# A change to a kernel

A Trainium2 kernel in raw Bass. Each change is traced through the code before it is run; then its result is given, and at the end why.

## The inputs

The reference program's inputs, by name, type and shape:

~~~text
x: float32 [8, 128, 256]
ctx_2048: float32 [8, 128, 256]
mask_BxSxS2_ff0: float32 [8, 128, 128]
mask_BxS2_bk0: bool [8, 128]
g_xattn: float32 [4]
g_ffn: float32 [4]
L0_xattn_ssm_kernel: float32 [16, 256]
L0_xattn_D: float32 [16]
L0_ffn_router_w: float32 [32, 256]
L0_ffn_e_bias: float32 [32]
L0_ffn_W_gate: float32 [32, 256, 128]
L0_ffn_W_up: float32 [32, 256, 128]
L0_ffn_W_down: float32 [32, 128, 256]
L0_ffn_shared_gate: float32 [256, 256]
L0_ffn_shared_up: float32 [256, 256]
L0_ffn_shared_down: float32 [256, 256]
L1_xattn_Wq: float32 [256, 256]
L1_xattn_bq: float32 [256]
L1_xattn_Wkv: float32 [256, 512]
L1_xattn_bkv: float32 [512]
L1_xattn_Wp: float32 [256, 256]
L1_xattn_bp: float32 [256]
L1_ffn_router_w: float32 [16, 256]
L1_ffn_router_bias: float32 [16]
L1_ffn_Wu: float32 [16, 256, 128]
L1_ffn_Wg: float32 [16, 256, 128]
L1_ffn_Wd: float32 [16, 128, 256]
L1_ffn_Su: float32 [1, 256, 256]
L1_ffn_Sg: float32 [1, 256, 256]
L1_ffn_Sd: float32 [1, 256, 256]
L2_xattn_Wq: float32 [256, 256]
L2_xattn_bq: float32 [256]
L2_xattn_Wk: float32 [256, 256]
L2_xattn_bk: float32 [256]
L2_xattn_Wv: float32 [256, 256]
L2_xattn_bv: float32 [256]
L2_ffn_gate_w: float32 [1024, 256]
L2_ffn_gate_b: float32 [1024]
L2_ffn_val_w: float32 [1024, 256]
L2_ffn_val_b: float32 [1024]
L2_ffn_out_w: float32 [256, 1024]
L2_ffn_out_b: float32 [256]
L3_ffn_Wg: float32 [256, 8]
L3_ffn_w1: float32 [8, 256, 1024]
L3_ffn_w2: float32 [8, 1024, 256]
~~~

## The kernel

This version passes the check below. Parts that the changes do not touch are left out, as marked.

~~~python
from contextlib import ExitStack
import concourse.bass as bass
from concourse import mybir
P = 128
NT = 8
T = P * NT
D = 256
DC = D // P
LN_EPS = 1e-5
MAGIC = 12582912.0
F32 = mybir.dt.float32
BF16 = mybir.dt.bfloat16
# ... lines 13 to 20 left out
class Chain:
    def __init__(self, eng, sem):
        self.eng, self.sem, self.n = eng, sem, 0
    def mark(self, ins):
        self.n += 1
        return ins.then_inc(self.sem, 1)
    def wait(self):
        self.eng.wait_ge(self.sem, self.n)
    def step(self, ins):
        self.mark(ins)
        self.wait()
def build(nc, A, out):
    ctx = ExitStack()
    sems = {}
    def sem(name):
        if name not in sems:
            sems[name] = ctx.enter_context(nc.semaphore(name))
        return sems[name]
    def sb(name, shape, dt=F32):
        return ctx.enter_context(nc.sbuf_tensor(name, shape, dt))
    with ctx:
        psum = ctx.enter_context(nc.psum_tensor("psum", [P, 8 * 512], F32))
        bank = [psum[:, i * 512:(i + 1) * 512] for i in range(8)]
# ... lines 44 to 48 left out
        ident = sb("ident", [P, P])
# ... lines 50 to 54 left out
        tg = sb("tg", [P, 8])
# ... lines 56 to 61 left out
        both = sb("both", [P, ARENA + WRING])
        arena = both[:, 0:ARENA]
        wring = both[:, ARENA:ARENA + WRING]
        class Region:
            def __init__(self, buf, size):
                self.buf, self.at, self.size = buf, 0, size
            def f32(self, *shape):
                n = 1
                for s in shape:
                    n *= s
                v = self.buf[:, self.at:self.at + n]
                self.at += n
                assert self.at <= self.size, self.at
                return shaped(v, shape)
# ... lines 76 to 93 left out
        def bcast(ap, axis, n):
            dims = [list(d) for d in ap.ap]
            dims.insert(axis, [0, n])
            return bass.AP(tensor=ap.tensor, offset=ap.offset, ap=dims)
# ... lines 98 to 114 left out
        def ln_begin(dve, seq, k, part):
            some = slice(*ln_parts(k)[part])
# ... lines 117 to 119 left out
        def ln_finish(dve, seq, k, part):
            lo, hi = ln_parts(k)[part]
            some = slice(lo, hi)
# ... lines 123 to 137 left out
        def ln_scalar(act, k, meanwhile=None):
            parts = ln_parts(k)
            for part, (lo, hi) in enumerate(parts):
                act.wait_ge(sem("var_ready"), ln_roots(k) + part + 1)
                nc.scalar.activation(std[:, lo:hi], var_eps[:, lo:hi], ACT.Sqrt).then_inc(sem("std_ready"), 1)
                if len(parts) > 1 and not meanwhile:
                    evacuate_T(act, xnT, sem("xnT_blocks"), sem("xnT_ready"), turned(k), part)
# ... lines 145 to 150 left out
        def evacuate_T(act, dst, blocks, ready, k, only=None):
            for half in range(2) if only is None else (only,):
                for c in range(DC):
                    act.wait_ge(blocks, 4 * k + 2 * half + c + 1)
                    nc.scalar.copy(dst[:, c, half * 512:(half + 1) * 512], bank[2 * half + c][:]).then_inc(ready, 1)
        def transpose_T(pe, src, blocks, before_tile=None, between=None):
            for half in range(2):
                if half and between:
                    between()
                for t in range(4):
                    if before_tile:
                        before_tile(half * 4 + t)
                    for c in range(DC):
                        last = nc.tensor.transpose(bank[2 * half + c][:, t * P:(t + 1) * P],
                                                   src[:, half * 4 + t, c * P:(c + 1) * P], ident[:])
                        if t == 3:
                            last.then_inc(blocks, 1)
# ... lines 168 to 181 left out
        def l0x_sync(sp):
            sp.dma_start(ctok[:], A["ctx"].rearrange("b s d -> s b d")).then_inc(sem("ctx_loaded"), 16)
            sp.dma_start(x[:], A["x"].rearrange("b s d -> s b d")).then_inc(sem("x_loaded"), 16)
# ... lines 185 to 189 left out
        def l0x_scalar(act):
            act.dma_start(gates[:, 0:4], A["g_xattn"].rearrange("(o n) -> o n", o=1).to_broadcast([P, 4])).then_inc(sem("gates_loaded"), 16)
            act.dma_start(gates[:, 4:8], A["g_ffn"].rearrange("(o n) -> o n", o=1).to_broadcast([P, 4])).then_inc(sem("gates_loaded"), 16)
            act.wait_ge(sem("gates_loaded"), 32)
            nc.scalar.activation(tg[:], gates[:], ACT.Tanh).then_inc(sem("tg_ready"), 1)
            evacuate_T(act, cT, sem("cT_blocks"), sem("cT_ready"), 0)
            def copy_cTr():
                for half in range(2):
                    for c in range(DC):
                        act.wait_ge(sem("cTr_blocks"), 2 * half + c + 1)
                        nc.scalar.copy(cTr[:, c, half * 512:(half + 1) * 512], bank[4 + 2 * half + c]).then_inc(sem("cTr_ready"), 1)
            ln_scalar(act, 0, copy_cTr)
        def l0x_gpsimd(pool):
            nc.gpsimd.memset(ident[:], 0.0).then_inc(sem("pool_consts"), 1)
# ... lines 204 to 208 left out
            nc.gpsimd.affine_select(out=ident[:], in_=ident[:], compare_op=ALU.not_equal, fill=1.0, base=0,
                                    pattern=[[-1, P]], channel_multiplier=1).then_inc(sem("ident_ready"), 1)
            nc.gpsimd.affine_select(out=identb[:], in_=identb[:], compare_op=ALU.not_equal, fill=1.0, base=0,
                                    pattern=[[-1, P]], channel_multiplier=1).then_inc(sem("ident_ready"), 1)
            nc.gpsimd.affine_select(out=flip, in_=flip, compare_op=ALU.not_equal, fill=1.0, base=-(P - 1),
                                    pattern=[[1, P]], channel_multiplier=1).then_inc(sem("ident_ready"), 1)
            pool.dma_start(kpad[:, P:P + L], A["ssm"]).then_inc(sem("ssm_loaded"), 16)
            pool.dma_start(dcol[:], A["ssm_d"]).then_inc(sem("ssm_loaded"), 16)
# ... lines 217 to 255 left out
        def l0x_vector(dve, seq):
            ln_vector(dve, seq, 0)
            dve.wait_ge(sem("xnT_ready"), 4)
            for h in range(H0):
# ... lines 260 to 263 left out
                for c in range(DC):
                    q = xnT[:, c, :].rearrange("p (b s) -> p b s", b=NT)[:, :, h * HD0:(h + 1) * HD0]
                    nc.vector.tensor_tensor(prod[:, s, c, :].rearrange("p (b j i) -> p b j i", b=NT, j=HD0),
                                            bank[2 * s + c][:].rearrange("p (b j i) -> p b j i", b=NT, j=HD0),
                                            bcast(q, 2, HD0), ALU.mult).then_inc(sem("prod_ready"), 1)
# ... lines 269 to 274 left out
            for t in range(0, NT, 2):
# ... lines 276 to 278 left out
                dve.wait_ge(sem("conv_out"), t + 2)
                seq.mark(nc.vector.scalar_tensor_tensor(x[:, t:t + 2, :].rearrange("p a d -> p (a d)"),
                                                        bank[4 + t // 2][:], tg[:, 0:1],
                                                        x[:, t:t + 2, :].rearrange("p a d -> p (a d)"),
                                                        ALU.mult, ALU.add))
            seq.wait()
            tile_stats(seq, (NT - 2, NT - 1))
        def added_up(before, **counts):
# ... lines 287 to 299 stand in the diff
                self.rows = rows_buf
                self.rowsT = r.f32(DC, self.slots)
                self.weight = r.f32(NT, E)
                self.sel = r.f32(NT, E)
                self.selb = r.bf16(NT, E)
                self.keep = r.f32(NT, E)
                self.code = r.f32(NT, E)
                self.wkeep = r.f32(NT, E)
                self.code8 = r.f32(NT, 8)
                self.kcode = r.f32(NT, K)
                self.kept = r.f32(NT, K)
                self.slot = r.f32(NT, K)
                self.idx_f = r.f32(NT, K)
                self.match = r.f32(NT, K, E)
                self.kweight = r.f32(NT, K)
                self.gathered = r.f32(8, D)
                self.code_base = sb(f"{name}_code_base", [P, E])
                self.spare = sb(f"{name}_spare", [P, NT, K])
                self.idx_to = sb(f"{name}_idx_to", [P, NT, K], I32)
                self.idx_from = sb(f"{name}_idx_from", [P, NT, K], I32)
            def sem(self, what):
                return sem(f"moe_{what}")
            def wait(self, eng, what, n):
                eng.wait_ge(self.sem(what), n + self.before.get(what, 0))
# ... lines 324 to 328 left out
            def clear_rows(self, sp):
                sp.wait_ge(sem("small_consts"), 1)
                sp.dma_start(self.x_dram[0:self.slots, :].rearrange("(g p) d -> p g d", p=P),
                             bcast(zeros[:], 1, self.blocks)).then_inc(self.sem("cleared"), 16)
            def constants(self, pool):
                nc.gpsimd.iota(self.code_base[:], pattern=[[-self.C, self.E]], base=int(self.BIG), channel_multiplier=0,
                               allow_small_or_imprecise_dtypes=True).then_inc(self.sem("consts"), 1)
                nc.gpsimd.iota(self.spare[:], pattern=[[P, NT], [T, self.K]], base=self.slots, channel_multiplier=1,
                               allow_small_or_imprecise_dtypes=True).then_inc(self.sem("consts"), 1)
            def positions_tensor(self, pe, ps):
                E = self.E
                self.wait(pe, "sel_ready", 1)
                pe.wait_ge(sem("small_consts"), 2)
# ... lines 342 to 347 left out
            def slots_vector(self, dve, seq, ps):
                E, K = self.E, self.K
                pos = ps[:, 0:NT * E].rearrange("p (t e) -> p t e", t=NT)
                self.wait(dve, "pos_ready", 1)
                self.wait(dve, "consts", 2)
                seq.mark(nc.vector.scalar_tensor_tensor(self.keep, pos, float(self.C), self.sel, ALU.is_lt, ALU.mult))
                seq.step(nc.vector.scalar_tensor_tensor(self.code, pos, -1.0, bcast(self.code_base[:], 1, NT), ALU.mult, ALU.add))
                seq.mark(nc.vector.tensor_tensor(self.code, self.code, self.keep, ALU.mult))
                seq.step(nc.vector.tensor_tensor(self.wkeep, self.weight, self.keep, ALU.mult))
                for t in range(NT):
                    seq.mark(nc.vector.max(self.code8[:, t, :], self.code[:, t, :]))
                seq.wait()
                seq.step(nc.vector.tensor_copy(self.kcode, self.code8[:, :, 0:K]))
                seq.mark(nc.vector.tensor_scalar(self.kept, self.kcode, 0.0, None, ALU.is_gt))
                seq.step(nc.vector.tensor_scalar(self.slot, self.kcode, -1.0, self.BIG, ALU.mult, ALU.add))
# ... lines 363 to 369 stand in the diff
                seq.step(nc.vector.tensor_scalar(self.kweight, self.kweight, tg[:, self.gate:self.gate + 1], None, ALU.mult))
            def scatter_gpsimd(self, pool):
                self.wait(pool, "idx_ready", 2)
                self.wait(pool, "cleared", 16)
                for t in range(NT):
                    for k in range(self.K):
                        nc.gpsimd.indirect_dma_start(
                            out=self.x_dram[:, :], out_offset=bass.IndirectOffsetOnAxis(ap=self.idx_to[:, t, k:k + 1], axis=0),
                            in_=xn[:, t, :], in_offset=None).then_inc(self.sem("scattered"), 16)
            def load_rows_sync(self, sp):
# ... lines 380 to 391 stand in the diff
                        for g in range(g0, min(g0 + 4, self.blocks)):
                            last = nc.tensor.transpose(bank[2 + n % 2][:, (g - g0) * P:(g - g0 + 1) * P],
                                                       self.rows[:, g, c * P:(c + 1) * P], ident[:])
                        last.then_inc(self.sem("rowsT_blocks"), 1)
                        n += 1
                self.wait(pe, "rowsT_ready", n)
            def rows_scalar(self, act):
                n = 0
                for g0 in range(0, self.blocks, 4):
                    for c in range(DC):
                        self.wait(act, "rowsT_blocks", n + 1)
                        w = min(4, self.blocks - g0) * P
                        nc.scalar.copy(self.rowsT[:, c, g0 * P:g0 * P + w], bank[2 + n % 2][:, 0:w]).then_inc(self.sem("rowsT_ready"), 1)
# ... lines 405 to 418 left out
            def combine_vector(self, dve, first=0, end=None, seq=None):
                end = end or NT * self.K
                n = first
                for t in range(NT):
                    for k in range(self.K):
                        if not first <= t * self.K + k < end:
                            continue
                        self.wait(dve, f"gathered{n % 8}", 16 * (n // 8 + 1))
                        if k:
                            self.wait(dve, "added", n)
                        nc.vector.scalar_tensor_tensor(x[:, t, :], self.gathered[:, n % 8, :], self.kweight[:, t, k:k + 1],
                                                       x[:, t, :], ALU.mult, ALU.add).then_inc(self.sem("added"), 1)
                        n += 1
                        if seq and k == self.K - 1:
                            self.wait(dve, "added", n)
                            tile_stats(seq, (t,))
                self.wait(dve, "added", n)
        class Dense:
            def __init__(self, name, n, gate, w, loaded, hid, scratch, scale=None, earlier=0, ends=False):
                self.name, self.n, self.gate, self.w, self.loaded = name, n, gate, w, loaded
                self.hid, self.scratch, self.scale, self.earlier = hid, scratch, scale, earlier
                self.ends = ends
            def sem(self, what):
                return sem(f"dense_{what}")
            def wait(self, eng, what, n):
                per_chunk = 4 if what in ("down_done", "x_added") else 2
                eng.wait_ge(self.sem(what), n + per_chunk * self.earlier)
# ... lines 446 to 484 left out
            def vector(self, dve, seq):
                def up(m):
                    for half in range(2):
                        u = 2 * m + half
                        self.wait(dve, "silu_done", u + 1)
                        if m >= 2:
                            self.wait(dve, "down_done", 4 * (m - 2) + 2 * half + 2)
                        nc.vector.tensor_tensor(self.hid[:, m % 2, half * 512:(half + 1) * 512], self.scratch[:, half, :],
                                                bank[2 * half + 1][:], ALU.mult).then_inc(self.sem("h_ready"), 1)
                def down(m):
                    for v in range(4 * m, 4 * m + 4):
                        t = 2 * (v % 4)
                        if self.ends and m == self.n - 1 and t:
                            self.wait(dve, "x_added", v)
                            tile_stats(seq, (t - 2, t - 1))
                        self.wait(dve, "down_done", v + 1)
                        if v >= 4:
                            self.wait(dve, "x_added", v - 3)
                        if self.scale is None:
                            nc.vector.scalar_tensor_tensor(x[:, t:t + 2, :].rearrange("p a d -> p (a d)"), bank[4 + v % 4][:],
                                                           tg[:, self.gate:self.gate + 1],
                                                           x[:, t:t + 2, :].rearrange("p a d -> p (a d)"),
                                                           ALU.mult, ALU.add).then_inc(self.sem("x_added"), 1)
                        else:
                            for i in range(2):
                                ins = nc.vector.scalar_tensor_tensor(x[:, t + i, :], bank[4 + v % 4][:, i * D:(i + 1) * D],
                                                                     self.scale(m, t + i), x[:, t + i, :], ALU.mult, ALU.add)
                                if i == 0:
                                    seq.mark(ins)
                            seq.wait()
                            ins.then_inc(self.sem("x_added"), 1)
# ... lines 516 to 524 left out
        onesf = sb("onesf", [P, P])
# ... lines 526 to 528 left out
        before = sb("before", [P, P], BF16)
# ... lines 530 to 532 left out
        E0, K0, C0, NG0, TOPG = 32, 4, 40, 8, 3
# ... lines 534 to 544 left out
        mval = r.f32(NT, E0 + 8)
        mtop = r.f32(NT, 8)
        mrep = r.f32(NT, E0 + 8)
        wsum = r.f32(NT)
        sh_hid = r.f32(2, T)
        sh_scr = r.f32(2, 512)
        exp_x = r.f32(4, DC, C0)
        exp_s = r.f32(2, P)
        exp_h = r.f32(2, P)
# ... lines 554 to 559 stand in the diff
        shared0 = Dense("shared0", 2, 4, lambda m: SH0[:, m, :], dense_small_loaded, sh_hid, sh_scr)
        def l0f_sync(sp):
            sp.dma_start(rw0[:], A["l0_router"].rearrange("(c p) e -> p c e", p=P)).then_inc(sem("small_loaded"), 16)
            sp.dma_start(ebias[:], A["l0_ebias"].rearrange("(o n) -> o n", o=1).to_broadcast([P, E0])).then_inc(sem("small_loaded"), 16)
            sp.dma_start(SH0[:], A["l0_shared"].rearrange("m p n -> p m n")).then_inc(sem("small_loaded"), 16)
            moe0.clear_rows(sp)
            for s in range(RING0):
                sp.dma_start(w0[:, s, :], A["l0_experts"][s]).then_inc(sem(f"ring_loaded{s}"), 16)
        def l0f_sync2(sp):
            moe0.load_rows_sync(sp)
            with sp.Fori(1, E0 // RING0) as it:
                for s in range(RING0):
                    sp.wait_ge(sem("block_down_done"), (it - 1) * RING0 + s + 1)
                    sp.dma_start(w0[:, s, :], A["l0_experts"][bass.ds(it * RING0 + s, 1)].rearrange("o p n -> p (o n)"))\
                      .then_inc(sem(f"ring_loaded{s}"), 16)
        def l0f_gpsimd(pool):
            nc.gpsimd.memset(zeros[:], 0.0).then_inc(sem("small_consts"), 1)
            nc.gpsimd.affine_select(out=before[:], in_=onesb[:], compare_op=ALU.is_ge, fill=0.0, base=-1,
                                    pattern=[[1, P]], channel_multiplier=-1).then_inc(sem("small_consts"), 1)
            moe0.constants(pool)
            nc.gpsimd.memset(bp2[:], 0.0).then_inc(sem("small_consts"), 1)
            nc.gpsimd.memset(bv4[:], 0.0).then_inc(sem("small_consts"), 1)
            nc.gpsimd.memset(onesf[:], 1.0).then_inc(sem("small_consts"), 1)
            pool.wait_ge(sem("small_consts"), 5)
            nc.gpsimd.affine_select(out=first_row[:], in_=onesf[:], compare_op=ALU.is_ge, fill=0.0, base=0,
                                    pattern=[[0, P]], channel_multiplier=-1).then_inc(sem("small_consts"), 1)
# ... lines 586 to 588 left out
        def l0f_tensor(pe):
# ... lines 590 to 603 left out
            with pe.Fori(0, E0 // RING0) as it:
                def up(s):
                    e = it * RING0 + s
                    pe.wait_ge(sem(f"ring_loaded{s}"), (it + 1) * 16)
                    pe.wait_ge(sem("exp_x_ready"), e + 1)
                    if s >= 2:
                        pe.wait_ge(sem("block_h_ready"), e - 1)
                    w = w0[:, s, 0:2 * DC * P].rearrange("p (j c n) -> p j c n", j=2, c=DC)
                    for c in range(DC):
                        last = nc.tensor.matmul(bank[s % 2][0:C0, 0:2 * P].rearrange("p (j n) -> p j n", j=2), exp_x[:, s % 4, c, :],
                                                w[:, :, c, :], start=(c == 0), stop=(c == DC - 1))
                    last.then_inc(sem("block_up_done"), 1)
                def turn(s):
# ... lines 617 to 620 left out
                    nc.tensor.transpose(bank[4 + s % 2][:, 0:P], exp_h[:, s % 2, :], ident[:]).then_inc(sem("block_h_turned"), 1)
                def down(s):
                    e = it * RING0 + s
                    pe.wait_ge(sem("block_hT_ready"), e + 1)
                    if s >= 2:
                        pe.wait_ge(sem("block_y_ready"), e - 1)
                    nc.tensor.matmul(bank[2 + s % 2][0:C0, 0:D], exp_hT[:, s % 2, :], w0[:, s, 2 * DC * P:2 * DC * P + D],
                                     start=True, stop=True).then_inc(sem("block_down_done"), 1)
# ... lines 629 to 635 left out
                pe.wait_ge(sem("block_y_ready"), it * RING0 + RING0)
        def l0f_scalar(act):
            ln_scalar(act, 1)
            act.wait_ge(sem("router0_done"), 1)
            nc.scalar.activation(scores0.rearrange("p t e -> p (t e)"), bank[4][:, 0:NT * E0], ACT.Sigmoid).then_inc(sem("scores0_ready"), 1)
# ... lines 641 to 643 left out
            with act.Fori(0, E0 // RING0) as it:
# ... lines 645 to 655 left out
                act.wait_ge(sem("block_y_ready"), it * RING0 + RING0)
                act.dma_start(moe0.y_dram[bass.ds(it * RING0 * C0, RING0 * C0), :].rearrange("(e c) d -> c e d", c=C0),
                              y0[0:C0, bass.ds(it * RING0, RING0), :]).then_inc(moe0.sem("y_stored"), 16)
        def l0f_vector(dve, seq):
# ... lines 660 to 692 left out
            moe0.wait(dve, "rowsT_ready", (moe0.blocks + 3) // 4 * DC)
            with dve.Fori(0, E0 // RING0) as it:
                def slots(s):
                    nc.vector.tensor_copy(exp_x[:, s % 4], moe0.rowsT[:, :, bass.ds((it * RING0 + s) * C0, C0)]).then_inc(sem("exp_x_ready"), 1)
# ... lines 697 to 747 left out
        rv.at = RING0 * 768
# ... lines 749 to 760 left out
        r.at = overlay
# ... lines 762 to 783 left out
            sp.wait_ge(sem("small_consts"), 4)
# ... lines 785 to 793 left out
        def l1x_gpsimd(pool):
            nc.gpsimd.memset(minus_base[:], -HALF_BASE).then_inc(sem("small_consts"), 1)
            nc.gpsimd.memset(identh[:], 0.0).then_inc(sem("small_consts"), 1)
            pool.wait_ge(sem("small_consts"), 8)
            nc.gpsimd.affine_select(out=identh[:], in_=identh[:], compare_op=ALU.not_equal, fill=1.0, base=0,
                                    pattern=[[-1, P]], channel_multiplier=1).then_inc(sem("small_consts"), 1)
            nc.gpsimd.iota(block_no[:], pattern=[[1, NB3]], base=0, channel_multiplier=0,
                           allow_small_or_imprecise_dtypes=True).then_inc(sem("small_consts"), 1)
# ... lines 802 to 908 left out
            pe.wait_ge(sem("small_consts"), 9)
# ... lines 910 to 917 left out
            pe.wait_ge(sem("small_consts"), 6)
# ... lines 919 to 985 left out
        def take2(dve, seq, j, dst, first, n, banks=4):
# ... lines 987 to 1004 left out
        def combine0_vector(dve, seq):
            k3 = kf2.rearrange("p t (h d) -> p (t h) d", h=H2)
            ka = ka2.rearrange("p t h r -> p (t h) r")
            def part(i):
# ... lines 1009 to 1029 left out
        def l1x_vector(dve, seq):
            ln_vector(dve, seq, 2)
            for half in range(2):
                four, some = slice(4 * half, 4 * half + 4), slice(4 * half * H2, (4 * half + 4) * H2)
# ... lines 1034 to 1052 left out
            def scale_out(g):
                dve.wait_ge(sem("e2_ready"), GH2 * NT * (g + 1))
                some = slice(g * GH2, (g + 1) * GH2)
# ... lines 1056 to 1122 left out
        at = r.at
# ... lines 1124 to 1155 left out
        class Grouped:
            PARTS = ((0, 3), (3, 15), (15, NB3))
            def __init__(self, earlier):
                self.before = earlier.totals()
                self.x_dram = nc.dram_tensor("grouped_x_dram", [NB3 * P, D], F32)
                self.y_dram = nc.dram_tensor("grouped_y_dram", [NB3 * P, D], F32)
            def sem(self, what):
                return sem(f"moe_{what}")
            def wait(self, eng, what, n):
                eng.wait_ge(self.sem(what), n + self.before.get(what, 0))
# ... lines 1166 to 1169 left out
        moe3 = Grouped(moe0)
# ... lines 1171 to 1176 left out
        def l1f_sync2(sp):
# ... lines 1178 to 1180 left out
            for n in range(H2 * NT):
                if not turned_by_tensor(n):
                    l1x_turn_sync(sp, n)
                if n % 8 == 3:
                    some = slice(n // 8 * 2, min(n // 8 * 2 + 2, NB3))
# ... lines 1186 to 1197 left out
        def l1f_tensor(pe):
# ... lines 1199 to 1233 left out
            def up(b):
                moe3.wait(pe, "rowsT_ready", b + 1)
                if b >= 2:
                    block_wait(pe, "h_ready", b - 1)
                w = w3[:, bass.ds(starts[b], WN3)][:, 0:2 * D].rearrange("p (j c n) -> p j c n", j=2, c=DC)
                for c in range(DC):
                    last = nc.tensor.matmul(bank[b % 2][:, 0:2 * P].rearrange("p (j n) -> p j n", j=2), xT3[:, b % 4, c, :],
                                            w[:, :, c, :], start=(c == 0), stop=(c == DC - 1))
                last.then_inc(sem("block_up_done"), 1)
# ... lines 1243 to 1247 left out
            def down(b):
                block_wait(pe, "hT_ready", b + 1)
                if b >= 2:
                    block_wait(pe, "y_ready", b - 1)
                w = w3[:, bass.ds(starts[b], WN3)][:, 2 * D:3 * D]
                nc.tensor.matmul(bank[6 + b % 2][:, 0:D], hT3[:, b % 2, :], w, start=True, stop=True).then_inc(sem("block_down_done"), 1)
# ... lines 1254 to 1319 left out
            dve.wait_ge(sem("small_consts"), 10)
# ... lines 1321 to 1379 left out
        r.at = 19 * 1024
# ... lines 1381 to 1403 left out
        class Attention:
            def __init__(self, name, gate, q, k, v, earlier):
                self.name, self.gate, self.q, self.k, self.v, self.earlier = name, gate, q, k, v, earlier
            def sem(self, what):
                return sem(f"attn_{what}")
            def wait(self, eng, what, n):
                per_run = NT if what in ("p_ready", "out_done") else 2
                eng.wait_ge(self.sem(what), n + per_run * self.earlier)
# ... lines 1412 to 1429 left out
            def scalar(self, act):
# ... lines 1431 to 1434 left out
                for i in range(2):
                    self.wait(act, "p_blocks", i + 1)
                    nc.scalar.copy(pT4[:, 4 * i:4 * i + 4, :].rearrange("p b q -> p (b q)"), bank[6 + i]).then_inc(self.sem("pT_ready"), 1)
# ... lines 1438 to 1469 left out
        def l2x_sync2(sp):
            shared0.wait(sp, "down_done", 8)
            for j, name in enumerate(("l2_wq", "l2_wk", "l2_wv")):
                sp.dma_start(wx4[:, j], A[name].rearrange("(c p) n -> p c n", p=P)).then_inc(sem("l2x_loaded"), 16)
# ... lines 1474 to 1497 left out
        def l2x_scalar(act):
# ... lines 1499 to 1506 left out
            for b in range(4):
                act.wait_ge(sem("v4_done"), b + 1)
                nc.scalar.copy(v4[:, 2 * b:2 * b + 2, :].rearrange("p t d -> p (t d)"), bank[b]).then_inc(sem("v4_ready"), 1)
# ... lines 1510 to 1522 left out
        r.at = 14 * 1024
# ... lines 1524 to 1535 left out
        r.at = 10 * 1024
# ... lines 1537 to 1546 left out
        def l2f_bias_sync(sp):
            for j in range(2):
                sp.dma_start(bias5[:, j, :], A[("l2_gate_b", "l2_val_b")[j]].rearrange("(p n) -> p n", p=P)).then_inc(sem("l2f_bias_loaded"), 16)
        def l2f_sync(sp):
# ... lines 1551 to 1553 left out
            sp.dma_start(bout5, A["l2_out_b"].rearrange("(o n) -> o n", o=1).to_broadcast([P, D])).then_inc(sem("l2f_bias_loaded"), 16)
            sp.wait_ge(sem("l2f_bias_loaded"), 16 * 6)
            for j in range(2):
                for a in range(PARTS5):
                    row = ROWS5 * j + PARTS5 * a
                    sp.dma_start(biasT5[row:row + PARTS5, j, :], bias5_dram[:, j, :]).then_inc(sem("l2f_bias_loaded"), 16)
        BIAS5_LOADS = 16 * 12
        def split3(seq, part, left, src):
            seq.step(nc.vector.tensor_copy(part(0), src))
            seq.step(nc.vector.tensor_tensor(left, src, part(0), ALU.subtract))
            seq.step(nc.vector.tensor_copy(part(1), left))
            seq.step(nc.vector.tensor_tensor(left, left, part(1), ALU.subtract))
            return nc.vector.tensor_copy(part(2), left)
        def bias5_vector(dve, seq):
            dve.wait_ge(sem("l2f_bias_loaded"), 32)
            split3(seq, lambda i: bias5_parts[:, i], bias5_left[:], bias5[:]).then_inc(sem("bias5_split"), 1)
        def l2f_sync2(sp):
# ... lines 1571 to 1580 stand in the diff
        def wsum_tensor(pe):
            pe.wait_ge(sem("wabs_done"), 3)
            pe.wait_ge(sem("small_consts"), 6)
            block_wait(pe, "h_ready", NB3)
            nc.tensor.matmul(bank[0][:, 0:3], onesf[:], wabs5[:], start=True, stop=True).then_inc(sem("wsum_done"), 1)
        def ternary_vector(dve, seq):
            dve.wait_ge(sem("gam5_ready"), 1)
            for j in range(3):
                seq.mark(nc.vector.tensor_scalar(w5[:, j, :], w5[:, j, :], igam5[:, j:j + 1], 1.0, ALU.mult, ALU.min))
# ... lines 1590 to 1595 left out
        def l2f_tensor(pe):
# ... lines 1597 to 1609 left out
            def up(t):
                for j in range(2):
                    if t:
                        pe.wait_ge(sem(("silu5_ready", "h5_made")[j]), t)
                    for half in range(2):
                        cols = slice(half * 512, (half + 1) * 512)
                        nc.tensor.matmul(bank[2 * j + half], invT5[:, t * P:(t + 1) * P], biasT5[:, j, cols],
                                         start=True, stop=False)
                        for c in range(DC):
                            last = nc.tensor.matmul(bank[2 * j + half], xqT5[:, c, t * P:(t + 1) * P],
                                                    w5q[:, j, c * HID + half * 512:c * HID + (half + 1) * 512],
                                                    start=False, stop=(c == DC - 1))
                    last.then_inc(sem("up5_done"), 1)
# ... lines 1623 to 1629 left out
            def down(t):
                pe.wait_ge(sem("hqT5_ready"), t + 1)
                if t == 0:
                    pe.wait_ge(sem("w5q_ready"), 3)
                if t >= 2:
                    pe.wait_ge(sem("y5_ready"), t - 1)
                for c in range(HC):
                    last = nc.tensor.matmul(bank[6 + t % 2][:, 0:D], hqT5[:, t % 2, c * P:(c + 1) * P],
                                            w5q[:, 2, c * D:(c + 1) * D], start=(c == 0), stop=(c == HC - 1))
                last.then_inc(sem("down5_done"), 1)
# ... lines 1640 to 1646 left out
        def l2f_scalar(act):
            ln_scalar(act, 5)
            for n in range(2):
                act.wait_ge(sem("xqT5_blocks"), n + 1)
                nc.scalar.copy(xqT5[:, :, n * 512:(n + 1) * 512], bf(n).rearrange("p (c t) -> p c t", c=DC)).then_inc(sem("xqT5_ready"), 1)
            act.wait_ge(sem("xqT5_blocks"), 3)
            act.wait_ge(sem("bias5_split"), 3)
            nc.scalar.copy(invT5[0:2 * ROWS5, :], bf(2)[0:2 * ROWS5, :]).then_inc(sem("xqT5_ready"), 1)
            for t in range(NT + 2):
# ... lines 1656 to 1660 left out
                if t >= 2:
# ... lines 1662 to 1664 left out
                    nc.scalar.copy(hqT5[:, t % 2, :], bf(4 + t % 2)).then_inc(sem("hqT5_ready"), 1)
# ... lines 1666 to 1674 left out
        def l2f_vector(dve, seq):
# ... lines 1676 to 1695 left out
            nc.vector.tensor_copy(inv5, bcast(inv5_parts.rearrange("p a t j -> p t j a"), 4, PARTS5)).then_inc(sem("xq5_ready"), 1)
# ... lines 1697 to 1750 left out
            ln_vector(dve, seq, 6)
            dve.wait_ge(sem("mask6_steps"), 2)
            seq.step(nc.vector.tensor_reduce(valid6, mask6, AX.X, ALU.max))
            attn6.vector(dve, seq, mask6, off6, valid6)
        E7, K7, C7, FF7 = 8, 2, 320, 1024
        FC7 = FF7 // P
        JT7 = [(0, P), (P, P), (2 * P, C7 - 2 * P)]
        rw7 = sb("rw7", [P, DC, E7])
# ... lines 1759 to 1765 stand in the diff
        total7 = r.f32(NT)
        val7 = r.f32(NT, E7 + 8)
        top7 = r.f32(NT, 8)
# ... lines 1769 to 1774 stand in the diff
            moe7.clear_rows(sp)
# ... lines 1776 to 1824 stand in the diff
            seq.mark(nc.vector.memset(val7[:, :, E7:E7 + 8], NONE))
            seq.step(nc.vector.tensor_copy(val7[:, :, 0:E7], probs7))
            top_mask(seq, val7, top7, rep7, E7, K7, moe7.sel)
# ... lines 1828 to 1858 stand in the diff
        def _(sp):
            l0x_sync(sp)
            l0f_sync(sp)
            l1x_sync(sp)
            l0f_sync2(sp)
            l2f_bias_sync(sp)
            l1f_sync(sp)
            l1f_sync2(sp)
            l2f_sync2(sp)
            l2x_sync(sp)
            l2x_sync2(sp)
# ... lines 1870 to 1880 stand in the diff
            l0f_gpsimd(pool)
            l0f_gpsimd2(pool)
            l1x_gpsimd(pool)
            l1x_rounds_gpsimd(pool)
            l1f_gpsimd(pool)
            l3x_gpsimd(pool)
            l3f_gpsimd(pool)
            l3f_gpsimd2(pool)
# ... lines 1889 to 1919 left out
def kernel(**inputs):
# ... lines 1921 to 1929 left out
    def chunks(w):
        return w.reshape(D, -1, P).transpose(1, 0, 2)
    def packed(a, b, down):
        n = a.shape[0]
        parts = [w.reshape(n, DC, P, P).transpose(0, 2, 1, 3).reshape(n, P, DC * P) for w in (a, b)]
# ... lines 1935 to 1967 left out
~~~

## The check

Each version is built for the chip and then run in the instruction-level simulator with its race detector on. The run must end, and the outputs must be finite and agree with the reference within bounds. A version can fail by a data race, a semaphore race, a deadlock, NaN or inf, wrong values, a read of memory that it has not written, or a refusal by the build. The simulator fills memory that was never written with NaN and refuses most reads of bytes that still belong to an earlier tile. The race detector takes semaphore waits and drains, with what follows from them, as order. Queue order serves between TensorE's matmuls and transposes, except in the row-tile case below; on another engine it does not order a compute instruction's write after an earlier compute instruction's read, whatever the distance. It also counts as data races, when nothing orders them, two engines on one PSUM bank and 32-partition quadrant, reads included; two matmuls from different row tiles of one tiling mode into one bank and quadrant; and two Pool instructions in which different Q7 cores both read or both write the same 16 partitions, the cores being counted from each operand's start partition. A wait on an engine's compute instruction covers its earlier compute instructions. Most reads of SBUF or PSUM bytes last written under another tensor's name are refused, padding included.

## Change 1, to the kernel above

~~~diff
--- before.py
+++ after.py
@@ -287,13 +287,14 @@
             return {what: before.get(what, 0) + n for what, n in counts.items()}
         class Moe:
             BIG = 8192.0
-            def __init__(self, name, E, K, C, gate, rows_buf, r, stores, earlier=None):
+            def __init__(self, name, E, K, C, gate, rows_buf, r, stores, earlier=None, gathered_slots=None):
                 self.name, self.E, self.K, self.C, self.gate = name, E, K, C, gate
                 self.slots = E * C
+                self.gathered_slots = gathered_slots or self.slots
                 self.y_done = 16 * stores
                 self.before = earlier.totals() if earlier else {}
                 self.blocks = self.slots // P
-                self.part = 4 * ((self.blocks + 11) // 12)
+                self.parts = (0, 4, 12, 20) if self.blocks > 12 else (0, 4, 8, self.blocks)
                 assert self.slots % P == 0
                 self.x_dram = nc.dram_tensor(f"{name}_x_dram", [self.slots + K * T, D], F32)
                 self.y_dram = nc.dram_tensor(f"{name}_y_dram", [self.slots, D], F32)
@@ -363,7 +364,16 @@
                 seq.step(nc.vector.tensor_tensor(self.idx_f, self.slot, self.spare[:], ALU.subtract))
                 seq.step(nc.vector.tensor_tensor(self.idx_f, self.idx_f, self.kept, ALU.mult))
                 nc.vector.tensor_tensor(self.idx_to[:], self.idx_f, self.spare[:], ALU.add).then_inc(self.sem("idx_ready"), 1)
+                if self.gathered_slots < self.slots:
+                    seq.step(nc.vector.tensor_scalar(self.kept, self.kcode, self.BIG - self.gathered_slots, None, ALU.is_gt))
                 nc.vector.tensor_tensor(self.idx_from[:], self.slot, self.kept, ALU.mult).then_inc(self.sem("idx_ready"), 1)
+                if self.gathered_slots < self.slots:
+                    own_w, own_code = self.last_weight, self.last_code
+                    e = self.gathered_slots // self.C
+                    seq.mark(nc.vector.tensor_copy(own_code, self.code[:, :, e]))
+                    seq.step(nc.vector.tensor_scalar(own_w, self.wkeep[:, :, e], tg[:, self.gate:self.gate + 1], None, ALU.mult))
+                    nc.vector.tensor_tensor(self.diag, bcast(ident[:], 1, NT), bcast(own_code, 2, P), ALU.mult).then_inc(self.sem("diag_ready"), 1)
+                    seq.step(nc.vector.memset(self.wkeep[:, :, e:e + 1], 0.0))
                 seq.step(nc.vector.tensor_tensor(self.match, bcast(self.code, 2, K), bcast(self.kcode, 3, E), ALU.is_equal))
                 seq.step(nc.vector.tensor_tensor(self.match, self.match, bcast(self.wkeep, 2, K), ALU.mult))
                 seq.step(nc.vector.tensor_reduce(self.kweight, self.match, AX.X, ALU.add))
@@ -380,12 +390,12 @@
                 self.wait(sp, "scattered", 16 * NT * self.K)
                 rows = self.x_dram[0:self.slots, :].rearrange("(g p) d -> p g d", p=P)
                 for n in range(3):
-                    some = slice(self.part * n, min(self.part * (n + 1), self.blocks))
+                    some = slice(self.parts[n], self.parts[n + 1])
                     sp.dma_start(self.rows[:, some, :], rows[:, some, :]).then_inc(self.sem(f"part{n}_loaded"), 16)
             def rows_tensor(self, pe):
                 n = 0
                 for g0 in range(0, self.blocks, 4):
-                    self.wait(pe, f"part{g0 // self.part}_loaded", 16)
+                    self.wait(pe, f"part{sum(g0 >= at for at in self.parts[1:3])}_loaded", 16)
                     for c in range(DC):
                         if n >= 2:
                             self.wait(pe, "rowsT_ready", n - 1)
@@ -554,6 +564,7 @@
         exp_hT = r.f32(2, C0)
         y0 = r.f32(E0, D)
         RING0 = 8
+        RING0_LOADS = 16 * (E0 // RING0)
         w0 = wring[:, 0:RING0 * 768].rearrange("p (s n) -> p s n", s=RING0)
         def dense_small_loaded(pe, m):
             pe.wait_ge(sem("small_loaded"), 16 * 3)
@@ -1571,10 +1582,10 @@
             block_wait(sp, "y_ready", NB3)
             for j, name in enumerate(("l2_gate_w", "l2_val_w", "l2_out_w")):
                 sp.dma_start(w5[:, j, :].rearrange("p (c n) -> p c n", n=HID if j < 2 else D),
-                             A[name].rearrange("(c p) n -> p c n", p=P)).then_inc(sem(f"w5_loaded{j}"), 16)
+                             A[name].rearrange("(c p) n -> p c n", p=P)).then_inc(sem(f"ring_loaded{4 + j}"), 16)
         def wabs_scalar(act):
             for j in range(3):
-                act.wait_ge(sem(f"w5_loaded{j}"), 16)
+                act.wait_ge(sem(f"ring_loaded{4 + j}"), RING0_LOADS + 16)
                 if j:
                     act.wait_ge(sem("wabs_done"), j)
                 nc.scalar.activation(wjunk5, w5[:, j, :], ACT.Abs, accum_out=wabs5[:, j:j + 1]).then_inc(sem("wabs_done"), 1)
@@ -1759,7 +1770,8 @@
         WN7 = DC * FF7 + FC7 * D
         w7 = wring[:, 0:2 * WN7].rearrange("p (s n) -> p s n", s=2)
         r = Region(arena, ARENA)
-        moe7 = Moe("moe7", E7, K7, C7, 7, r.f32(E7 * C7 // P, D), r, 0, earlier=moe3)
+        LAST7 = E7 - 1
+        moe7 = Moe("moe7", E7, K7, C7, 7, r.f32(E7 * C7 // P, D), r, 0, earlier=moe3, gathered_slots=LAST7 * C7)
         probs7 = r.f32(NT, E7)
         shifted7 = r.f32(NT, E7)
         mx7 = r.f32(NT)
@@ -1769,6 +1781,11 @@
         rep7 = r.f32(NT, E7 + 8)
         h7 = r.f32(2, FC7, C7)
         y7 = r.f32(2, 3, D)
+        own7 = r.f32(3, T)
+        moe7.diag = r.f32(NT, P)
+        moe7.last_code = r.f32(NT)
+        moe7.last_weight = r.f32(NT)
+        own7_code = sb("own7_code", [P, 3])
         def l3f_sync(sp):
             sp.wait_ge(sem("small_loaded"), 16 * 5)
             sp.dma_start(rw7[:], A["l3_router"].rearrange("(c p) e -> p c e", p=P)).then_inc(sem("small_loaded"), 16)
@@ -1776,49 +1793,85 @@
         def l3f_sync2(sp):
             sp.wait_ge(sem("down5_done"), NT)
             for i in range(2):
-                sp.dma_start(w7[:, i, :], A["l3_experts"][i]).then_inc(sem(f"w7_loaded{i}"), 16)
+                sp.dma_start(w7[:, i, 0:DC * FF7], A["l3_experts"][i][:, 0:DC * FF7]).then_inc(sem(f"ring_loaded{i}"), 16)
+                sp.dma_start(w7[:, i, DC * FF7:WN7], A["l3_experts"][i][:, DC * FF7:WN7]).then_inc(sem(f"ring_loaded{2 + i}"), 16)
             moe7.load_rows_sync(sp)
-            with sp.Fori(1, E7 // 2) as it:
-                for i in range(2):
-                    sp.wait_ge(sem("down7_done"), (it - 1) * 6 + 3 * i + 3)
-                    sp.dma_start(w7[:, i, :], A["l3_experts"][bass.ds(it * 2 + i, 1)].rearrange("o p n -> p (o n)"))\
-                      .then_inc(sem(f"w7_loaded{i}"), 16)
+            for e in range(2, E7):
+                i = e % 2
+                sp.wait_ge(sem("up7_done"), (e - 1) * FC7)
+                sp.dma_start(w7[:, i, 0:DC * FF7], A["l3_experts"][e][:, 0:DC * FF7]).then_inc(sem(f"ring_loaded{i}"), 16)
+                sp.wait_ge(sem("down7_done"), (e - 1) * 3)
+                sp.dma_start(w7[:, i, DC * FF7:WN7], A["l3_experts"][e][:, DC * FF7:WN7]).then_inc(sem(f"ring_loaded{2 + i}"), 16)
         def l3f_tensor(pe):
             ln_tensor(pe, 7)
             pe.wait_ge(sem("small_loaded"), 16 * 6)
             router_tensor(pe, E7, rw7, bank[4], 7)
             moe7.positions_tensor(pe, bank[5])
+            pe.wait_ge(moe7.sem("diag_ready"), 1)
+            pe.wait_ge(sem("small_consts"), 6)
+            for half in range(2):
+                nc.tensor.matmul(bank[6 + half], onesf[:], moe7.diag[:, 4 * half:4 * half + 4, :].rearrange("p t n -> p (t n)"),
+                                 start=True, stop=True).then_inc(sem("codes7_done"), 1)
             moe7.rows_tensor(pe)
-            with pe.Fori(0, E7 // 2) as it:
-                for i in range(2):
-                    pe.wait_ge(sem(f"w7_loaded{i}"), (it + 1) * 16)
-                    for f in range(FC7):
-                        u = (it * 2 + i) * FC7 + f
-                        if i or f >= 4:
-                            pe.wait_ge(sem("h7_ready"), u - 3)
-                        for c in range(DC):
-                            last = nc.tensor.matmul(bank[f % 4][:, 0:C7], w7[:, i, c * FF7 + f * P:c * FF7 + (f + 1) * P],
-                                                    moe7.rowsT[:, c, bass.ds((it * 2 + i) * C7, C7)], start=(c == 0), stop=(c == DC - 1))
-                        last.then_inc(sem("up7_done"), 1)
-                for i in range(2):
-                    pe.wait_ge(sem("h7_ready"), (it * 2 + i + 1) * FC7)
-                    for j, (lo, n) in enumerate(JT7):
-                        if i:
-                            pe.wait_ge(sem("y7_ready"), it * 6 + j + 1)
-                        for f in range(FC7):
-                            last = nc.tensor.matmul(bank[4 + j][0:n, 0:D], h7[:, i, f, lo:lo + n],
-                                                    w7[:, i, DC * FF7 + f * D:DC * FF7 + (f + 1) * D], start=(f == 0), stop=(f == FC7 - 1))
-                        last.then_inc(sem("down7_done"), 1)
-                pe.wait_ge(sem("y7_ready"), it * 6 + 6)
+            def up(e, chunks):
+                i = e % 2
+                for f in chunks:
+                    u = e * FC7 + f
+                    if f == 0:
+                        pe.wait_ge(sem(f"ring_loaded{i}"), RING0_LOADS + 16 * (e // 2 + 1))
+                    if u >= 4:
+                        pe.wait_ge(sem("h7_ready"), u - 3)
+                    for c in range(DC):
+                        last = nc.tensor.matmul(bank[f % 4][:, 0:C7], w7[:, i, c * FF7 + f * P:c * FF7 + (f + 1) * P],
+                                                moe7.rowsT[:, c, e * C7:(e + 1) * C7], start=(c == 0), stop=(c == DC - 1))
+                    last.then_inc(sem("up7_done"), 1)
+            def down(e, j):
+                i = e % 2
+                lo, n = JT7[j]
+                if j == 0:
+                    pe.wait_ge(sem(f"ring_loaded{2 + i}"), RING0_LOADS + 16 * (e // 2 + 1))
+                    pe.wait_ge(sem("h7_ready"), (e + 1) * FC7)
+                if e:
+                    pe.wait_ge(sem("y7_ready"), 3 * (e - 1) + j + 1)
+                for f in range(FC7):
+                    last = nc.tensor.matmul(bank[4 + j][0:n, 0:D], h7[:, i, f, lo:lo + n],
+                                            w7[:, i, DC * FF7 + f * D:DC * FF7 + (f + 1) * D], start=(f == 0), stop=(f == FC7 - 1))
+                last.then_inc(sem("down7_done"), 1)
+            def own_rows(j):
+                pe.wait_ge(sem("y7_last"), j + 1)
+                for t in range(NT):
+                    last = nc.tensor.matmul(bank[t // 2][:, t % 2 * D:(t % 2 + 1) * D], own7[:, j, t * P:(t + 1) * P],
+                                            y7[:, LAST7 % 2, j, :], start=(j == 0 and t % 2 == 0), stop=(j == 2), skip_group_check=True)
+                    if j == 2 and t % 2:
+                        last.then_inc(sem("own7_done"), 1)
+            up(0, range(FC7))
+            for e in range(E7):
+                if e < LAST7:
+                    up(e + 1, range(2))
+                    for j in range(3):
+                        down(e, j)
+                    up(e + 1, range(2, FC7))
+            pe.wait_ge(sem("own7_ready"), 6)
+            down(LAST7, 0)
+            down(LAST7, 1)
+            own_rows(0)
+            down(LAST7, 2)
+            own_rows(1)
+            own_rows(2)
         def l3f_scalar(act):
             ln_scalar(act, 7)
             small_softmax_scalar(act, 2, shifted7, probs7)
             moe7.rows_scalar(act)
-            with act.Fori(0, E7 // 2) as it:
-                for i in range(2):
-                    for f in range(FC7):
-                        act.wait_ge(sem("up7_done"), (it * 2 + i) * FC7 + f + 1)
-                        nc.scalar.activation(h7[:, i, f, :], bank[f % 4][:, 0:C7], ACT.Relu).then_inc(sem("h7_ready"), 1)
+            for e in range(E7):
+                for f in range(FC7):
+                    act.wait_ge(sem("up7_done"), e * FC7 + f + 1)
+                    if e >= 2 and f == 0:
+                        act.wait_ge(sem("down7_done"), 3 * (e - 1))
+                    nc.scalar.activation(h7[:, e % 2, f, :], bank[f % 4][:, 0:C7], ACT.Relu).then_inc(sem("h7_ready"), 1)
+            act.wait_ge(sem("y7_stored1"), 32 * (E7 // 2 - 1))
+            for j, (lo, n) in enumerate(JT7):
+                act.wait_ge(sem("down7_done"), 3 * LAST7 + j + 1)
+                nc.scalar.copy(y7[0:n, LAST7 % 2, j, :], bank[4 + j][0:n, 0:D]).then_inc(sem("y7_last"), 1)
         def l3f_vector(dve, seq):
             ln_vector(dve, seq, 7)
             small_softmax_vector(dve, seq, 2, E7, bank[4], shifted7, probs7, mx7, total7)
@@ -1828,31 +1881,41 @@
             nc.vector.tensor_copy(moe7.selb, moe7.sel).then_inc(moe7.sem("sel_ready"), 1)
             seq.step(nc.vector.tensor_tensor(moe7.weight, moe7.sel, probs7, ALU.mult))
             moe7.slots_vector(dve, seq, bank[5])
-            with dve.Fori(0, E7 // 2) as it:
-                for i in range(2):
-                    for j, (lo, n) in enumerate(JT7):
-                        dve.wait_ge(sem("down7_done"), (it * 2 + i) * 3 + j + 1)
-                        nc.vector.tensor_copy(y7[0:n, i, j, :], bank[4 + j][0:n, 0:D]).then_inc(sem("y7_ready"), 1)
-                for i in range(2):
-                    dve.wait_ge(sem(f"y7_stored{i}"), it * 32 + 32)
-            moe7.combine_vector(dve, 0, NT * K7 // 2)
-            nc.vector.engine_nop().then_inc(sem("x_final"), 1)
-            moe7.combine_vector(dve, NT * K7 // 2)
-            nc.vector.engine_nop().then_inc(sem("x_final"), 1)
+            moe7.wait(dve, "consts", 3)
+            nc.vector.memset(y7[P // 2:P, :, 2, :], 0.0).then_inc(sem("own7_ready"), 1)
+            for half in range(2):
+                dve.wait_ge(sem("codes7_done"), half + 1)
+                for j in range(3):
+                    nc.vector.tensor_scalar(own7[:, j, half * 512:(half + 1) * 512], bank[6 + half], own7_code[:, j:j + 1], None,
+                                            ALU.is_equal).then_inc(sem("own7_ready"), 1)
+            for e in range(LAST7):
+                i = e % 2
+                for j, (lo, n) in enumerate(JT7):
+                    dve.wait_ge(sem("down7_done"), 3 * e + j + 1)
+                    if e >= 2 and j == 0:
+                        dve.wait_ge(sem(f"y7_stored{i}"), 32 * (e // 2))
+                    nc.vector.tensor_copy(y7[0:n, i, j, :], bank[4 + j][0:n, 0:D]).then_inc(sem("y7_ready"), 1)
+            moe7.combine_vector(dve)
+            for b in range(4):
+                dve.wait_ge(sem("own7_done"), b + 1)
+                for t in (2 * b, 2 * b + 1):
+                    nc.vector.scalar_tensor_tensor(x[:, t, :], bank[b][:, t % 2 * D:(t % 2 + 1) * D], moe7.last_weight[:, t:t + 1],
+                                                   x[:, t, :], ALU.mult, ALU.add).then_inc(sem("x_final"), 1)
         def l3f_gpsimd(pool):
             moe7.constants(pool)
+            nc.gpsimd.iota(own7_code[:], pattern=[[-P, 3]], base=int(Moe.BIG) - LAST7 * C7, channel_multiplier=-1,
+                           allow_small_or_imprecise_dtypes=True).then_inc(moe7.sem("consts"), 1)
         def l3f_gpsimd2(pool):
             moe7.scatter_gpsimd(pool)
-            with pool.Fori(0, E7 // 2) as it:
-                for i in range(2):
-                    pool.wait_ge(sem("y7_ready"), (it * 2 + i) * 3 + 3)
-                    row = (it * 2 + i) * C7
-                    pool.dma_start(moe7.y_dram[bass.ds(row, 2 * P), :].rearrange("(j p) d -> p j d", p=P), y7[:, i, 0:2, :])\
-                        .then_inc(sem(f"y7_stored{i}"), 16)
-                    pool.dma_start(moe7.y_dram[bass.ds(row + 2 * P, C7 - 2 * P), :], y7[0:C7 - 2 * P, i, 2, :])\
-                        .then_inc(sem(f"y7_stored{i}"), 16)
-            for i in range(2):
-                pool.wait_ge(sem(f"y7_stored{i}"), 32 * (E7 // 2))
+            for e in range(LAST7):
+                i = e % 2
+                pool.wait_ge(sem("y7_ready"), 3 * e + 3)
+                pool.dma_start(moe7.y_dram[e * C7:e * C7 + 2 * P, :].rearrange("(j p) d -> p j d", p=P), y7[:, i, 0:2, :])\
+                    .then_inc(sem(f"y7_stored{i}"), 16)
+                pool.dma_start(moe7.y_dram[e * C7 + 2 * P:(e + 1) * C7, :], y7[0:C7 - 2 * P, i, 2, :])\
+                    .then_inc(sem(f"y7_stored{i}"), 16)
+            pool.wait_ge(sem("y7_stored0"), 32 * (E7 // 2))
+            pool.wait_ge(sem("y7_stored1"), 32 * (E7 // 2 - 1))
             moe7.gather_gpsimd(pool)
         block = ctx.enter_context(nc.Block())
         @block.sync
@@ -1870,11 +1933,11 @@
             l2f_sync(sp)
             l3f_sync(sp)
             l3f_sync2(sp)
-            for half in range(2):
-                tiles = slice(half * NT // 2, (half + 1) * NT // 2)
-                sp.wait_ge(sem("x_final"), half + 1)
+            for b in range(4):
+                tiles = slice(2 * b, 2 * b + 2)
+                sp.wait_ge(sem("x_final"), 2 * b + 2)
                 sp.dma_start(out[tiles].rearrange("b s d -> s b d"), x[:, tiles, :]).then_inc(sem("out_stored"), 16)
-            sp.wait_ge(sem("out_stored"), 32)
+            sp.wait_ge(sem("out_stored"), 64)
         @block.gpsimd
         def _(pool):
             l0x_gpsimd(pool)
~~~

### Trace

1. The diff in order.
 - `Moe.__init__`: adds `gathered_slots`; `part` becomes `parts`.
 - `slots_vector`: recomputes `kept`, makes `last_code`, `last_weight` and `diag`, zeroes column e of `wkeep`.
 - `load_rows_sync`, `rows_tensor`: use `parts`.
 - `RING0_LOADS`; `w5_loaded{j}` becomes `ring_loaded{4+j}`, `w7_loaded{i}` becomes `ring_loaded{i}` and `ring_loaded{2+i}`.
 - Layer-3 buffers: `own7`, `diag`, `last_*` in the arena, and `own7_code`.
 - `l3f_sync2`, `l3f_tensor`, `l3f_scalar`, `l3f_vector`, `l3f_gpsimd`, `l3f_gpsimd2`: loops unrolled, expert 7 combined by matmul. Banks 0-3 up and own rows, 4-6 down, 6-7 codes.
 - Output stored in four pieces.

2. `parts`: moe0 has 32*40/128 = 10 blocks, giving (0,4,8,10), the former split. moe7 has 2560/128 = 20, giving (0,4,12,20). Groups g0 = 0,4,8,12,16 wait for parts 0,1,1,2,2. Each group lies in the part awaited. Closed.

3. `slots_vector`, e = 2240/320 = 7. The old `kept` is read by the `idx_f` product, a `seq.step`, so overwriting it is ordered. The new test `kcode > 8192-2240 = 5952` means slot < 2240; expert 7's largest code is exactly 5952, which fails, so its index becomes 0. Row 0 of `y_dram` is written by expert 0. `last_weight` reads `wkeep` after a step and before the memset, which comes after another step. Expert 7's `kweight` is therefore 0. Values agree.

4. Codes: `diag[q,t,n] = ident[q,n]*code[q,t]`, and the onesf product puts code[n,t] on every partition, 512 columns per bank. `own7_code` is 5952 - 128j - p, equal to the code when position = 128j + p. For j = 2, p >= 64 the position would be 320 or more, excluded by `keep`. `y7[64:128, :, 2, :]` is memset, so the product reads no unwritten partitions there. `onesf` is the fifth `small_consts` step and the tensor queue waits for 6. Closed.

5. Ring semaphores: four ring rounds on printed lines give 64 = RING0_LOADS. e = 0 waits for 80, e = 2 for 96, e = 6 for 128 on ring 0. The load for e = 2 follows `up7_done >= 8`, which follows the tensor queue's own wait for 80, so two loads are not in flight on one semaphore. The down half waits `down7_done >= 3`. Left-out lines could use these names again; the printed ones are consistent.

6. Up pipeline: u waits `h7_ready >= u-3`, so the bank's chunk u-4 is copied. `h7[e%2]` for e = 2 is written after `down7_done >= 3`, expert 0's downs. For e = 7 the wait is 18, expert 5 finished. Is there a cycle? up(2, 0..1) needs h7_ready 13 and 14, which belong to expert 1; down(1) needs 16, also expert 1, whose ups are already issued. No cycle.

7. y7 slots: e = 2 waits `y7_stored0 >= 32`, e = 6 waits 96. ScalarE writes slot 1 after `y7_stored1 >= 96`, which covers experts 1, 3, 5. Pool ends at 128 and 96. These totals match the stores.

8. `own7_ready` has 1 memset and 6 compares, 7 increments, but the tensor queue waits `pe.wait_ge(sem("own7_ready"), 6)`. Is the compare for half 1, j = 2 unordered with own_rows(2)? down(7,0) waits `y7_ready` 19, and those copies come after every compare on VectorE; a wait on an engine's compute instruction covers its earlier compute instructions. This one closes for `own7`.

9. The same compares read banks 6 and 7: `nc.vector.tensor_scalar(own7[...], bank[6 + half], ...)`. Down writes `bank[4 + j]`, so j = 2 writes bank 6, partitions 0-63. What holds down(0,2) until VectorE has read bank 6? Its lines: `if j == 0` waits `ring_loaded2 >= 80` and `h7_ready >= 8`; `if e:` skips the `y7_ready` wait for e = 0. The `own7_ready` wait stands only after the whole expert loop.

10. Could an indirect chain order it? `h7_ready` comes from ScalarE, which waits `up7_done`. The tensor queue's ups follow `rows_tensor`, which waits for the part loads; those follow `scattered`, which follows Pool's wait on `idx_ready >= 2`. VectorE raises `idx_ready` before `diag`, and so before the bank-6 compares. `codes7_done` goes from TensorE to VectorE only. `diag_ready` also precedes the compares. The w7 load waits on `down5_done`, long before. The first later signal from VectorE to TensorE is `y7_ready`, first awaited in down(1,0). So from `codes7_done` 1 on, VectorE's half-0 compares of bank 6 (three reads) and TensorE's down(0,2) write have no order between them. The scatter and loads probably take longer than the compares, but that is timing, not order. The Trainium skill's PSUM page treats a TensorE write and a VectorE read on one bank and quadrant as a collision, whatever the columns; here partitions 0-63 and columns 0-255 even overlap.

11. Banks 4 and 5 by contrast: their router and position reads precede `idx_ready`, so they are ordered through the scatter. Bank 7 is not written by down.

12. own_rows: banks 0-3 were drained by ScalarE before `h7_ready >= 64`, awaited in down(7,0). start is set once per bank, for t even and j = 0, so the odd tile's columns find clear bits and overwrite. x is added after `own7_done` b+1; output piece b waits `x_final` 2b+2. Store total 64. Closed.

13. Space: the moe7 region grows by 3072 + 1024 + 16 floats to about 24 thousand; ARENA is in left-out lines, so the total cannot be formed. Left open.

14. Weighing: the bank-6 overlap does not depend on values and no wait closes it on any schedule. The rest close, except the unseen arena size. The forecast is a data race reported on bank 6 between down(0,2) and the expert-7 code compares.

Verdict before the run: it fails with a data race (chance of passing: 8 in 100).

### Result

The version failed with a data race.

~~~text
PsumBankConflict: PSUM bank conflict (core 0): PE WRITE(psum) and the earlier DVE READ(psum) both use PSUM bank 6, partitions 0-31, and nothing orders them: the earlier instruction is DVE instruction #1108 and engine PE is only synchronized with DVE instructions through #1099.
Prior Instruction I-11111 : DVE TensorScalarPtr out=[dt.float32@both_set+22080:[[35840, 128], [1, 512]]] in=[dt.float32@psum_set+3072:[[4096, 128], [1, 512]], dt.float32@own7_code_set+2:[[3, 128], [1, 1]]] op0=AluOpType.is_equal reverse0=False op1=AluOpType.bypass reverse1=False apply_transpose=False is_tensor_scalar_addr=False is_scalar_tensor_tensor=False is_tensor_tensor_scan=False negate_second_output=False  update:S[own7_ready]++1
Current Instruction I-8480 :  PE Matmult out=[dt.float32@psum_set+3072:[[4096, 64], [1, 256]]] in=[dt.float32@both_set+27648:[[35840, 128], [1, 256]], dt.float32@both_set+13632:[[35840, 128], [1, 64]]] start_tensor_calc=True stop_tensor_calc=False tile_size=(128, 64) tile_position=(0, 0) 
~~~

## Trying a fix

Steps 9 and 10 found it: the reader, DVE #1108, is the half-0 compare with `own7_code` column 2; the writer is PE's `down(0, 2)` on bank 6; PE has DVE only through #1099. PE must await the compares before its first down, so the late `own7_ready` wait moves there, counting all 7.

~~~diff
--- before.py
+++ after.py
@@ -1846,4 +1846,5 @@
                         last.then_inc(sem("own7_done"), 1)
             up(0, range(FC7))
+            pe.wait_ge(sem("own7_ready"), 7)
             for e in range(E7):
                 if e < LAST7:
@@ -1852,5 +1853,4 @@
                         down(e, j)
                     up(e + 1, range(2, FC7))
-            pe.wait_ge(sem("own7_ready"), 6)
             down(LAST7, 0)
             down(LAST7, 1)
~~~

The memset and six compares give exactly 7 increments, so every read of banks 6 and 7 precedes the first down, and the own rows stay covered. VectorE needs only `consts` and `codes7_done` 2 to get there, both raised without any down, so no cycle forms. No space is added. The remaining risk is a fault hidden behind this one, such as reuse of arena bytes or ring semaphores in left-out lines. Chance of passing: 82 in 100.

The patched version passed the check.

The passing run confirms the order on bank 6; the patched version was not run on a chip. The patch cures the fault but adds more order than needed. The cause's "must await the compares before its first down" is too wide: `down(0, 2)` is the first bank-6 write, so count 4 there suffices, keeping overlap with the `half` 1 compares. The forecast's "needs only" omits `pos_ready`, also raised before any down.

## Why change 1 failed

The check's rule decides: two engines on one PSUM bank and quadrant need an order. Before the change no codes were read from bank 6 here; VectorE's reads of banks 4 and 5 were ordered through the scatter. The Trainium skill's PSUM page says the chip does not arbitrate: a collision raises an error and mostly gives wrong reads. By the code, a late read would find the output of `down(0, 2)` in place of the codes on partitions 0-63, columns 0-255.

The trace in hindsight. The forecast was right, and steps 9 and 10 decided it. Step 10's remark that scatter and loads "probably take longer" is a guess, kept out of the verdict. Step 13 rested on the left-out ARENA; the message's addresses now close it, since the `w7` operand at 27648 less 2048 puts `wring` at 25600, while `own7` starts at 20032 and the region ends at 24144. Step 5's doubt about left-out uses of the ring names is met by the passing run, since the patched version leaves those counts alone. Step 8's closing of the count 6 agrees with the code; raising it to 7 after the loop would not have cured the race, so the move is what matters.

To carry over. When a new reader is put on a PSUM bank that a loop later overwrites, check the loop's first trip separately: a wait guarded by `if e:` orders nothing there, and the reader's own input semaphore points the other way.
